# A change to a kernel

A Trainium2 kernel in Tile for eight cores. Each change is traced through the code before it is run; then its result is given, and at the end why.

## The reference

~~~python
import numpy as np
import jax
import jax.numpy as jnp
def _softmax(x, axis=-1):
    return jax.nn.softmax(x, axis=axis)
def _gelu(x):
    return jax.nn.gelu(x, approximate=True)
def _silu(x):
    return jax.nn.silu(x)
def _sigmoid(x):
    return jax.nn.sigmoid(x)
def _layernorm(x, axis=-1, eps=1e-05):
    m = jnp.mean(x, axis=axis, keepdims=True)
    v = jnp.var(x, axis=axis, keepdims=True)
    return (x - m) / jnp.sqrt(v + eps)
def _scatter_add(tgt, idx, src, axis=0):
    return tgt.at[idx].add(src)
def _segment_sum(src, seg, n):
    return jax.ops.segment_sum(src, seg, n)
kernel_name = 'mk_prb_d1_jaxref_r4_4f3c0f'
def setup_float32(seed: int=0):
    np.random.seed(seed)
    _w = jnp.asarray
    def _L0_attn_setup():
        import jax, jax.numpy as jnp
        import numpy as np
        N_HEADS = 16
        MAX_DIST = 64
        key = jax.random.key(0)
        ks = jax.random.split(key, 7)
        B, S, D = (16, 128, 256)
        hd = D // N_HEADS
        num_rel = 2 * MAX_DIST + 1
        s = 0.02
        return {'x': jax.random.normal(ks[0], (B, S, D), dtype=jnp.float32), 'Wq': jax.random.normal(ks[1], (D, D), dtype=jnp.float32) * s, 'Wk': jax.random.normal(ks[2], (D, D), dtype=jnp.float32) * s, 'Wv': jax.random.normal(ks[3], (D, D), dtype=jnp.float32) * s, 'Eq': jax.random.normal(ks[4], (num_rel, hd), dtype=jnp.float32) * s, 'Ek': jax.random.normal(ks[5], (num_rel, hd), dtype=jnp.float32) * s, 'Ev': jax.random.normal(ks[6], (num_rel, hd), dtype=jnp.float32) * s}
    _L0_attn_in = _L0_attn_setup()
    def _L0_ffn_setup():
        import jax, jax.numpy as jnp
        import numpy as np
        NUM_EXPERTS = 8
        NUM_SELECTED = 2
        EXPERT_CAPACITY = 128
        NUM_GROUPS = 8
        def _routing(xg, w_router):
            G, T, H = xg.shape
            logits = jnp.einsum('gth,he->gte', xg, w_router)
            probs = jax.nn.softmax(logits, axis=-1)
            _gate, idx = jax.lax.top_k(probs, NUM_SELECTED)
            idx_kt = jnp.swapaxes(idx, 1, 2).reshape(G, -1)
            expert_mask = jax.nn.one_hot(idx_kt, NUM_EXPERTS, dtype=jnp.int32)
            priority = jnp.cumsum(expert_mask, axis=1) * expert_mask - 1
            priority = priority.reshape(G, NUM_SELECTED, T, NUM_EXPERTS)
            priority = jnp.swapaxes(priority, 1, 2).max(axis=2)
            dispatch = jax.nn.one_hot(priority, EXPERT_CAPACITY, dtype=xg.dtype)
            combine = probs[..., None] * dispatch
            return (dispatch, combine)
        key = jax.random.key(0)
        k1, k2, k3, k4 = jax.random.split(key, 4)
        B, S, H, F = (8, 512, 256, 1024)
        return {'x': jax.random.normal(k1, (B, S, H), jnp.float32), 'w_router': jax.random.normal(k2, (H, NUM_EXPERTS), jnp.float32) * 0.02, 'wi': jax.random.normal(k3, (NUM_EXPERTS, H, F), jnp.float32) * 0.02, 'wo': jax.random.normal(k4, (NUM_EXPERTS, F, H), jnp.float32) * 0.02}
    _L0_ffn_in = _L0_ffn_setup()
    _d = {'L0_attn_x': _L0_attn_in['x'], 'L0_attn_Wq': _L0_attn_in['Wq'], 'L0_attn_Wk': _L0_attn_in['Wk'], 'L0_attn_Wv': _L0_attn_in['Wv'], 'L0_attn_Eq': _L0_attn_in['Eq'], 'L0_attn_Ek': _L0_attn_in['Ek'], 'L0_attn_Ev': _L0_attn_in['Ev'], 'L0_ffn_w_router': _L0_ffn_in['w_router'], 'L0_ffn_wi': _L0_ffn_in['wi'], 'L0_ffn_wo': _L0_ffn_in['wo']}
    _x0 = _d['L0_attn_x']
    _d['L0_attn_x'] = jax.random.normal(jax.random.fold_in(jax.random.key(0), 1), (8, 1024, 256), dtype=_x0.dtype)
    del _x0
    return _d
def reference_float32(L0_attn_x, L0_attn_Wq, L0_attn_Wk, L0_attn_Wv, L0_attn_Eq, L0_attn_Ek, L0_attn_Ev, L0_ffn_w_router, L0_ffn_wi, L0_ffn_wo):
    def _L0_attn_ref(x, Wq, Wk, Wv, Eq, Ek, Ev):
        import jax, jax.numpy as jnp
        import numpy as np
        N_HEADS = 16
        MAX_DIST = 64
        B, S, D = x.shape
        H = N_HEADS
        hd = D // H
        r = jnp.arange(S)
        rel = jnp.clip(r[:, None] - r[None, :], -MAX_DIST, MAX_DIST) + MAX_DIST
        def proj(W):
            return jnp.einsum('bsd,de->bse', x, W).reshape(B, S, H, hd).transpose(0, 2, 1, 3)
        q, k, v = (proj(Wq), proj(Wk), proj(Wv))
        a_q = Eq[rel]
        a_k = Ek[rel]
        a_v = Ev[rel]
        content = jnp.einsum('bhld,bhmd->bhlm', q, k)
        rel_k = jnp.einsum('bhld,lmd->bhlm', q, a_k)
        rel_q = jnp.einsum('bhmd,lmd->bhlm', k, a_q)
        pos_pos = jnp.einsum('lmd,lmd->lm', a_q, a_k)
        scale = 1.0 / hd ** 0.5
        logits = (content + rel_k + rel_q + pos_pos) * scale
        attn = jax.nn.softmax(logits, axis=-1)
        out = jnp.einsum('bhlm,bhmd->bhld', attn, v) + jnp.einsum('bhlm,lmd->bhld', attn, a_v)
        return out.transpose(0, 2, 1, 3).reshape(B, S, D)
    def _L0_ffn_ref(x, w_router, wi, wo):
        import jax, jax.numpy as jnp
        import numpy as np
        NUM_EXPERTS = 8
        NUM_SELECTED = 2
        EXPERT_CAPACITY = 128
        NUM_GROUPS = 8
        def _routing(xg, w_router):
            G, T, H = xg.shape
            logits = jnp.einsum('gth,he->gte', xg, w_router)
            probs = jax.nn.softmax(logits, axis=-1)
            _gate, idx = jax.lax.top_k(probs, NUM_SELECTED)
            idx_kt = jnp.swapaxes(idx, 1, 2).reshape(G, -1)
            expert_mask = jax.nn.one_hot(idx_kt, NUM_EXPERTS, dtype=jnp.int32)
            priority = jnp.cumsum(expert_mask, axis=1) * expert_mask - 1
            priority = priority.reshape(G, NUM_SELECTED, T, NUM_EXPERTS)
            priority = jnp.swapaxes(priority, 1, 2).max(axis=2)
            dispatch = jax.nn.one_hot(priority, EXPERT_CAPACITY, dtype=xg.dtype)
            combine = probs[..., None] * dispatch
            return (dispatch, combine)
        B, S, H = x.shape
        T = B * S // NUM_GROUPS
        xg = x.reshape(NUM_GROUPS, T, H)
        dispatch, combine = _routing(xg, w_router)
        expert_in = jnp.einsum('gth,gtec->gech', xg, dispatch)
        h = jax.nn.gelu(jnp.einsum('gech,ehf->gecf', expert_in, wi))
        expert_out = jnp.einsum('gecf,efh->gech', h, wo)
        out = jnp.einsum('gech,gtec->gth', expert_out, combine)
        return out.reshape(B, S, H)
    x = L0_attn_x
    xn = _layernorm(x, axis=-1)
    x = x + _L0_attn_ref(xn, L0_attn_Wq, L0_attn_Wk, L0_attn_Wv, L0_attn_Eq, L0_attn_Ek, L0_attn_Ev) + _L0_ffn_ref(xn, L0_ffn_w_router, L0_ffn_wi, L0_ffn_wo)
    return x
_drawn_inputs = setup_float32
def setup_float32(seed=0):
    import zlib
    import numpy as np
    out = dict(_drawn_inputs(seed))
    spreads = {}
    factors = {'L0_attn_Wq': 8.0,
     'L0_attn_Wk': 8.0,
     'L0_attn_Wv': 5.299,
     'L0_attn_Eq': 8.0,
     'L0_attn_Ek': 8.0,
     'L0_attn_Ev': 3.396,
     'L0_ffn_w_router': 2.834,
     'L0_ffn_wi': 2.693}
    for name, (base, spread) in spreads.items():
        noise = np.random.default_rng([zlib.crc32(name.encode()), seed]).standard_normal(out[name].shape)
        drawn = base * np.exp(spread * noise) if base else spread * noise
        out[name] = jnp.asarray(drawn.astype(out[name].dtype))
    for name, factor in factors.items():
        out[name] = (out[name] * factor).astype(out[name].dtype)
    return out
def setup_inputs():
    return {k: jnp.asarray(v).astype(jnp.bfloat16) for k, v in setup_float32(0).items()}
def reference(**inputs):
    out = reference_float32(**{k: v.astype(jnp.float32) for k, v in inputs.items()})
    return jax.tree.map(lambda v: v.astype(jnp.bfloat16), out)
~~~

## The kernel

This version passes the check below.

~~~python
import concourse.bass as bass
from concourse import mybir
BF = mybir.dt.bfloat16
F32 = mybir.dt.float32
I32 = mybir.dt.int32
U32 = mybir.dt.uint32
ALU = mybir.AluOpType
ACTF = mybir.ActivationFunctionType
AX = mybir.AxisListType
RW = 32 * 192 + 64
def input_shard_spec():
    return {"L0_attn_x": (("core_a", "core_b", "hbm"), None, None)}
def kernel(tc, ins, outs):
    from contextlib import ExitStack
    nc = tc.nc
    V, S, G, PE = nc.vector, nc.scalar, nc.gpsimd, nc.tensor
    x_d = ins["L0_attn_x"]
    out = outs[0]
    load = [0.0, 0.0]
    def mm(o, lhsT, rhs, start=True, stop=True, par=1):
        n = 1
        for d in rhs.shape[1:]:
            n *= d
        k, m = lhsT.shape[0], 1
        for d in lhsT.shape[1:]:
            m *= d
        load[0] += n * k * m / 16384
        load[1] += max(n * 0.513 / par, 28.5)
        return PE.matmul(o, lhsT=lhsT, rhs=rhs, start=start, stop=stop, skip_group_check=True)
    scr0 = nc.dram_tensor("scr0", [256, 16], BF, kind="Internal")
    scr1 = nc.dram_tensor("scr1", [256, 16], BF, kind="Internal")
    xbuf = nc.dram_tensor("xbuf", [1024, 256], BF, kind="Internal")
    ebuf = nc.dram_tensor("ebuf", [1024, 256], BF, kind="Internal")
    skw = {(g, s): nc.dram_tensor(f"skw{g}{s}", [128, RW], BF, kind="Internal") for g in range(4) for s in "qk"}
    es = ExitStack()
    with es:
        base = es.enter_context(tc.sbuf_pool(name="base", bufs=1))
        lgp = es.enter_context(tc.psum_pool(name="lgp", bufs=2))
        pop = es.enter_context(tc.psum_pool(name="pop", bufs=1))
        msp = es.enter_context(tc.psum_pool(name="msp", bufs=3))
        def bank(name="mb"):
            return msp.tile([128, 512], F32, name=name, tag="mb")
        mo = ExitStack()
        mpool = mo.enter_context(tc.sbuf_pool(name="mpool", bufs=1, side="right"))
        eo_ = ExitStack()
        early = eo_.enter_context(tc.sbuf_pool(name="early", bufs=1, side="right"))
        xt = base.tile([128, 8, 256], BF, name="xt")
        xv = x_d[0].rearrange("(t p) d -> p t d", p=128)
        for c in range(4):
            nc.sync.dma_start(out=xt[:, 2 * c:2 * c + 2, :], in_=xv[:, 2 * c:2 * c + 2, :])
        Er, Eb = {}, {}
        for nm in ("q", "k", "v"):
            d = ins["L0_attn_E" + nm]
            Er[nm] = early.tile([128, 16], BF, name="Er" + nm)
            nc.scalar.dma_start(out=Er[nm][:], in_=d[0:128, :])
            Eb[nm] = early.tile([128, 2, 16], BF, name="Eb" + nm)
            nc.scalar.dma_start(out=Eb[nm][:, 0, :], in_=d[0:1, :].partition_broadcast(128))
            nc.scalar.dma_start(out=Eb[nm][:, 1, :], in_=d[128:129, :].partition_broadcast(128))
        Er1q = early.tile([128, 16], BF, name="Er1q")
        nc.scalar.dma_start(out=Er1q[:], in_=ins["L0_attn_Eq"][1:129, :])
        Wraw = {}
        for nm in ("q", "k", "v"):
            Wraw[nm] = early.tile([128, 2, 256], BF, name="W" + nm)
            nc.sync.dma_start(out=Wraw[nm][:], in_=ins["L0_attn_W" + nm][:, :].rearrange("(k p) e -> p k e", p=128))
        wr = early.tile([128, 2, 8], BF, name="wr")
        nc.sync.dma_start(out=wr[:], in_=ins["L0_ffn_w_router"][:, :].rearrange("(k p) e -> p k e", p=128))
        ident = base.tile([128, 128], BF, name="ident")
        identL = base.tile([128, 128], BF, name="identL")
        identR = base.tile([128, 128], BF, name="identR")
        ones = base.tile([128, 128], BF, name="ones")
        triu = base.tile([128, 128], BF, name="triu")
        anti = base.tile([128, 128], BF, name="anti")
        iota_e = base.tile([128, 8], F32, name="iota_e")
        mneg = {s: base.tile([128, 128], BF, name="mneg" + s) for s in "qk"}
        zero = base.tile([128, 128], BF, name="zero")
        V.memset(ones[:], 1.0)
        V.memset(zero[:], 0.0)
        G.affine_select(out=ident[:], in_=ones[:], pattern=[[-1, 128]], compare_op=ALU.is_equal, fill=0.0,
                        base=0, channel_multiplier=1)
        G.affine_select(out=anti[:], in_=ones[:], pattern=[[1, 128]], compare_op=ALU.is_equal, fill=0.0,
                        base=-127, channel_multiplier=1)
        G.memset(mneg["q"][:], -1.0)
        G.memset(mneg["k"][:], -1.0)
        G.affine_select(out=mneg["q"][:], in_=mneg["q"][:], pattern=[[1, 128]], compare_op=ALU.is_ge, fill=0.0,
                        base=-127, channel_multiplier=1)
        G.affine_select(out=mneg["k"][0:64], in_=mneg["k"][0:64], pattern=[[1, 128]], compare_op=ALU.is_ge, fill=0.0,
                        base=-63, channel_multiplier=1)
        G.affine_select(out=mneg["k"][64:128], in_=mneg["k"][64:128], pattern=[[1, 128]], compare_op=ALU.is_ge,
                        fill=0.0, base=-127, channel_multiplier=1)
        G.affine_select(out=triu[:], in_=ones[:], pattern=[[1, 128]], compare_op=ALU.is_ge, fill=0.0,
                        base=0, channel_multiplier=-1)
        G.iota(iota_e[:], pattern=[[128, 8]], base=0, channel_multiplier=0, allow_small_or_imprecise_dtypes=True)
        V.memset(identL[:], 0.0)
        V.memset(identR[:], 0.0)
        V.tensor_copy(identL[0:64, 0:64], ident[0:64, 0:64])
        V.tensor_copy(identR[64:128, 64:128], ident[64:128, 64:128])
        pidx = base.tile([128, 1], I32, name="pidx")
        pmod = base.tile([128, 1], I32, name="pmod")
        rowc = base.tile([128, 2], F32, name="rowc")
        G.iota(pidx[:], pattern=[[0, 1]], base=0, channel_multiplier=1)
        V.tensor_single_scalar(pmod[:], pidx[:], 31, op=ALU.bitwise_and)
        V.tensor_scalar(rowc[:, 0:1], pmod[:], 17.0, None, op0=ALU.is_equal)
        V.tensor_scalar(rowc[:, 1:2], pmod[:], 16.0, None, op0=ALU.is_equal)
        A = {nm: base.tile([128, 4, 1024], BF, name="A" + nm) for nm in ("q0", "q1", "k0", "k1")}
        Vt = [base.tile([128, 8, 288], BF, name=f"V{i}") for i in range(2)]
        EVT = base.tile([128, 256, 16], BF, name="EVT")
        EVC = base.tile([128, 64, 2, 16], BF, name="EVC")
        OT = base.tile([128, 4, 1024], BF, name="OT")
        OTp = base.tile([128, 4, 1024], BF, name="OTp")
        TK = base.tile([128, 128], BF, name="TK")
        TQ = base.tile([128, 128], BF, name="TQ")
        NB = 2
        bqs = [base.tile([128, 4, 832], BF, name=f"bq{i}") for i in range(NB)]
        bks = [base.tile([128, 4, 832], BF, name=f"bk{i}") for i in range(NB)]
        for b in bks:
            V.memset(b[64:128, :, 0:64], 0.0)
            V.memset(b[0:64, :, 768:832], 0.0)
        pp_ = es.enter_context(tc.sbuf_pool(name="pp_", bufs=3))
        pw_ = es.enter_context(tc.sbuf_pool(name="pw_", bufs=1))
        PW = [{"d": pw_.tile([128, 128, 4, 4, 4], BF, name="PWd"), "c": pw_.tile([128, 64, 4, 4, 4], BF, name="PWc")}, None]
        G.memset(PW[0]["c"][64:128, :, 0], 0.0)
        RVTs = [pw_.tile([128, 64, 16], BF, name=f"RVT{i}") for i in range(2)]
        st_ = ExitStack()
        stp = st_.enter_context(tc.sbuf_pool(name="stp", bufs=1))
        stgs = [stp.tile([128, 64 + 16 * 192], BF, name=f"stg{i}") for i in range(3)]
        for s_ in stgs:
            V.memset(s_[:, 0:64], 0.0)
            V.memset(s_[:, 64:].rearrange("p (n c) -> p n c", c=192)[:, :, 128:192], 0.0)
        for i in range(2):
            V.memset(Vt[i][:, :, 0:272].rearrange("p t (h d) -> p t h d", d=17)[:, :, :, 16:17], 1.0)
            V.memset(Vt[i][:, :, 272:288], 0.0)
        st = early.tile([128, 8, 6], F32, name="st")
        mv = early.tile([128, 8, 2], F32, name="mv")
        rstd = early.tile([128, 8], F32, name="rstd")
        nmr = early.tile([128, 8], F32, name="nmr")
        epst = early.tile([128, 1], F32, name="epst")
        V.memset(epst[:], 1e-5)
        for t in range(8):
            V.bn_stats(st[:, t, :], xt[:, t, :])
            V.bn_aggr(mv[:, t, :], st[:, t, :])
        S.activation(rstd[:], mv[:, :, 1], ACTF.Ln, bias=epst[:])
        S.activation(rstd[:], rstd[:], ACTF.Exp, scale=-0.5)
        V.scalar_tensor_tensor(nmr[:], mv[:, :, 0], -1.0, rstd[:], op0=ALU.mult, op1=ALU.mult)
        xh = mpool.tile([128, 8, 256], BF, name="xh")
        xhT = early.tile([128, 2, 1024], BF, name="xhT")
        xlT = early.tile([128, 2, 1024], BF, name="xlT")
        Wp = {}
        for nm in ("q", "k"):
            Wp[nm] = early.tile([128, 2, 16, 32], BF, name="Wp" + nm)
            G.memset(Wp[nm][:], 0.0)
            for k in range(2):
                G.tensor_copy(Wp[nm][:, k, :, 0:16], Wraw[nm][:, k, :].rearrange("p (h d) -> p h d", d=16))
        Dd = {}
        for nm in ("q", "k", "v"):
            Dd[nm] = early.tile([128, 2, 16], BF, name="D" + nm)
            for i in range(2):
                V.tensor_tensor(Dd[nm][:, i, :], Er[nm][:], Eb[nm][:, i, :], op=ALU.subtract)
        Dq1 = early.tile([128, 16], BF, name="Dq1")
        V.tensor_tensor(Dq1[:], Er1q[:], Eb["q"][:, 0, :], op=ALU.subtract)
        ppt = early.tile([128, 2, 16], F32, name="ppt")
        pdf = early.tile([128, 2, 16], F32, name="pdf")
        ppr = early.tile([128, 2], F32, name="ppr")
        V.tensor_tensor(ppt[:, 0, :], Dd["q"][:, 0, :], Dd["k"][:, 0, :], op=ALU.mult)
        for a, nm in enumerate("qk"):
            V.tensor_tensor(pdf[:, a, :], Eb[nm][:, 1, :], Eb[nm][:, 0, :], op=ALU.subtract)
        V.tensor_tensor(ppt[:, 1, :], pdf[:, 0, :], pdf[:, 1, :], op=ALU.mult)
        V.reduce_sum(ppr[:], ppt[:], axis=AX.X)
        V.tensor_tensor(ppr[:, 0:1], ppr[:, 0:1], ppr[:, 1:2], op=ALU.subtract)
        Ds = early.tile([128, 2, 4, 32], BF, name="Ds")
        V.memset(Ds[:], 0.0)
        V.tensor_copy(Ds[:, 0, :, 0:16], Dd["k"][:, 1:2, :].to_broadcast([128, 4, 16]))
        V.tensor_copy(Ds[:, 1, :, 0:16], Dq1[:].unsqueeze(1).to_broadcast([128, 4, 16]))
        V.tensor_copy(Ds[:, 0, :, 17:18], ppr[:, 0:1].unsqueeze(1).to_broadcast([128, 4, 1]))
        for n, (tab, mov) in enumerate(((TK, anti), (TQ, ident))):
            tp = bank("tp")
            mm(tp[:, 0:128], Ds[:, n, :, :], mov[:])
            V.tensor_copy(tab[:], tp[:, 0:128])
        bvec = base.tile([128, 4], F32, name="bvec")
        bp = bank("bp")
        for a, nm in enumerate(("q", "k")):
            ebs = early.tile([128, 2, 4, 32], BF, name="Ebs" + nm)
            V.memset(ebs[:], 0.0)
            for i in range(2):
                V.tensor_copy(ebs[:, i, :, 0:16], Eb[nm][:, i:i + 1, :].to_broadcast([128, 4, 16]))
                mm(bp[:, 2 * a + i:2 * a + i + 1], ebs[0:1, i, :, :], ones[0:1, 0:1])
        for i in range(2):
            V.tensor_tensor(bvec[:, i:i + 1], bp[:, i:i + 1], rowc[:, 0:1], op=ALU.add)
            V.tensor_tensor(bvec[:, 2 + i:3 + i], bp[:, 2 + i:3 + i], rowc[:, 1:2], op=ALU.subtract)
        for t in range(8):
            V.tensor_scalar(xh[:, t, :], xt[:, t, :], mv[:, t, 0:1], rstd[:, t:t + 1], op0=ALU.subtract, op1=ALU.mult)
        ev = 0
        for hf in range(2):
            for k in range(2):
                tp = bank("tp")
                for tt in range(4):
                    t = hf * 4 + tt
                    mm(tp[:, tt * 128:(tt + 1) * 128], xh[:, t, k * 128:(k + 1) * 128], ident[:])
                (S.copy if k else V.tensor_copy)(xhT[:, k, hf * 512:(hf + 1) * 512], tp[:])
        def proj(g):
            for a, nm in enumerate(("k", "q")):
                b0 = 2 if nm == "k" else 0
                for hf in range(2):
                    pj = bank("pj")
                    for k in range(2):
                        mm(pj[:], Wp[nm][:, k, 4 * g:4 * g + 4, :], xhT[:, k, hf * 512:(hf + 1) * 512], k == 0, k == 1)
                    for i in range(2):
                        dst = A[nm + str(i)][:, g, hf * 512:(hf + 1) * 512]
                        bv = bvec[:, b0 + i:b0 + i + 1]
                        if i == 0:
                            S.activation(dst, pj[:], ACTF.Identity, bias=bv)
                        else:
                            V.tensor_scalar(dst, pj[:], bv, None, op0=ALU.add)
        for g in range(4):
            proj(g)
        for t in range(8):
            pj = bank("pj")
            for k in range(2):
                mm(pj[:, 0:256], xhT[:, k, t * 128:(t + 1) * 128], Wraw["v"][:, k, :], k == 0, k == 1)
            for i in range(2):
                V.tensor_tensor(Vt[i][:, t, 0:272].rearrange("p (h d) -> p h d", d=17)[:, :, 0:16],
                                pj[:, 0:256].rearrange("p (h d) -> p h d", d=16),
                                Eb["v"][:, i:i + 1, :].to_broadcast([128, 16, 16]), op=ALU.add)
        def ev_tables():
            zt = early.tile([128, 16], BF, name="zt")
            V.memset(zt[:], 0.0)
            nc.sync.dma_start(out=scr0[0:128, :], in_=zt[:])
            nc.sync.dma_start(out=scr0[128:256, :], in_=Dd["v"][:, 0, :])
            nc.sync.dma_start(out=scr1[0:128, :], in_=Dd["v"][:, 1, :])
            nc.sync.dma_start(out=scr1[128:256, :], in_=zt[:])
            G.memset(EVC[:], 0.0)
            for i, sc in enumerate((scr0[:, :], scr1[:, :])):
                er = early.tile([128, 128, 16], BF, name="er")
                nc.sync.dma_start(out=er[:], in_=bass.AP(tensor=sc.tensor, offset=sc.offset + 16,
                                                         ap=[[16, 128], [16, 128], [1, 16]]))
                for c4 in range(4):
                    tp = bank("tp")
                    mm(tp[:], anti[:], er[:, c4 * 32:c4 * 32 + 32, :])
                    S.copy(EVT[:, i * 128 + c4 * 32:i * 128 + c4 * 32 + 32, :],
                           tp[:].rearrange("p (c d) -> p c d", d=16))
            G.tensor_copy(EVC[64:128, :, 0, :], EVT[64:128, 192:256, :])
            G.tensor_copy(EVC[0:64, :, 1, :], EVT[0:64, 0:64, :])
        idx = mpool.tile([128, 2, 8], U32, name="idx")
        pk = mpool.tile([128, 2, 8], F32, name="pk")
        zx = mpool.tile([128, 256], BF, name="zx")
        V.memset(zx[:], 0.0)
        nc.sync.dma_start(out=xbuf[:, :].rearrange("(p n) d -> p n d", n=8), in_=zx[:].unsqueeze(1).to_broadcast([128, 8, 256]))
        def router():
            for t2 in range(4):
                tp = bank("tp")
                for tt in range(2):
                    t = t2 * 2 + tt
                    xf = early.tile([128, 256], F32, name="xf", bufs=2)
                    xl = early.tile([128, 256], BF, name="xl", bufs=2)
                    G.tensor_scalar(xf[:], xt[:, t, :], mv[:, t, 0:1], rstd[:, t:t + 1],
                                    op0=ALU.subtract, op1=ALU.mult)
                    G.tensor_tensor(xl[:], xf[:], xh[:, t, :], op=ALU.subtract)
                    for k in range(2):
                        mm(tp[:, k * 256 + tt * 128:k * 256 + (tt + 1) * 128], xl[:, k * 128:(k + 1) * 128], ident[:])
                yield
                V.tensor_copy(xlT[:, :, t2 * 256:(t2 + 1) * 256], tp[:].rearrange("p (k l) -> p k l", k=2))
            yield
            lgs = early.tile([128, 8, 8], F32, name="lgs")
            m8 = early.tile([128, 8, 8], F32, name="m8")
            rp = bank("rp")
            for t in range(8):
                for n, (src, k) in enumerate(((xhT, 0), (xhT, 1), (xlT, 0), (xlT, 1))):
                    mm(rp[:, t * 8:t * 8 + 8], src[:, k, t * 128:(t + 1) * 128], wr[:, k, :], n == 0, n == 3)
            V.tensor_copy(lgs[:], rp[:, 0:64].rearrange("p (t e) -> p t e", e=8))
            for t in range(8):
                V.max(m8[:, t, :], lgs[:, t, :])
            mk = early.tile([128, 2, 8, 8], BF, name="mk")
            for kk in range(2):
                V.tensor_tensor(mk[:, kk], lgs[:], m8[:, :, kk:kk + 1].to_broadcast([128, 8, 8]), op=ALU.is_equal)
            pr = early.tile([128, 8, 8], F32, name="pr")
            ssum = early.tile([128, 8], F32, name="ssum")
            V.tensor_tensor(pr[:], lgs[:], m8[:, :, 0:1].to_broadcast([128, 8, 8]), op=ALU.subtract)
            S.activation(pr[:], pr[:], ACTF.Exp)
            V.reduce_sum(ssum[:], pr[:], axis=AX.X)
            V.reciprocal(ssum[:], ssum[:])
            V.tensor_tensor(pr[:], pr[:], ssum[:].unsqueeze(2).to_broadcast([128, 8, 8]), op=ALU.mult)
            yield
            yield
            cp = bank("cp")
            mkf = mk[:].rearrange("p k t e -> p (k t) e")
            mm(cp[:, 0:128], triu[:], mk[:].rearrange("p k t e -> p (k t e)"), True, False)
            for s in range(15):
                mm(cp[:, (s + 1) * 8:128], ones[:], mkf[:, s:s + 1, :].to_broadcast([128, 15 - s, 8]), False, s == 14)
            cm = early.tile([128, 3, 2, 8, 8], F32, name="cm")
            rd = early.tile([128, 3, 2, 8], F32, name="rd")
            V.tensor_tensor(cm[:, 0], cp[:, 0:128].rearrange("p (k t e) -> p k t e", k=2, t=8), mk[:], op=ALU.mult)
            for kk in range(2):
                V.tensor_tensor(cm[:, 1, kk], mk[:, kk], iota_e[:].unsqueeze(1).to_broadcast([128, 8, 8]), op=ALU.mult)
                V.tensor_tensor(cm[:, 2, kk], mk[:, kk], pr[:], op=ALU.mult)
            V.reduce_sum(rd[:].rearrange("p a k t -> p (a k t)"), cm[:].rearrange("p a k t e -> p (a k t) e"), axis=AX.X)
            V.tensor_copy(pk[:], rd[:, 2])
            ovf = early.tile([128, 2, 8], F32, name="ovf")
            V.tensor_scalar(ovf[:], rd[:, 0], 128.5, 4096.0, op0=ALU.is_gt, op1=ALU.mult)
            V.scalar_tensor_tensor(ovf[:], rd[:, 0], -1.0, ovf[:], op0=ALU.add, op1=ALU.add)
            V.tensor_tensor(idx[:], ovf[:], rd[:, 1], op=ALU.add)
            sent = []
            for kk in range(2):
                for t in range(8):
                    d = G.indirect_dma_start(out=xbuf[:, :], out_offset=bass.IndirectOffsetOnAxis(ap=idx[:, kk, t:t + 1], axis=0),
                                             in_=xh[:, t, :], in_offset=None, bounds_check=1023, oob_is_err=False)
                    for p in sent:
                        tc.declare_no_dep(d.ins, p, reason="every token copy has a slot of its own")
                    sent.append(d.ins)
        wts = {}
        def load_wi(e):
            w = wpool.tile([128, 2, 1024], BF, name="wi")
            nc.sync.dma_start(out=w[:], in_=ins["L0_ffn_wi"][e].rearrange("(k p) f -> p k f", p=128))
            wts["i", e] = w
        def load_wo(e):
            w = wpool.tile([128, 8, 256], BF, name="wo")
            nc.sync.dma_start(out=w[:], in_=ins["L0_ffn_wo"][e].rearrange("(k p) f -> p k f", p=128))
            wts["o", e] = w
        def moe():
            hst = mpool2.tile([128, 4, 8, 128], BF, name="hst")
            gth = mpool2.tile([128, 8, 2, 256], BF, name="gth")
            G.memset(gth[:], 0.0)
            load_wi(0)
            for eb in range(2):
                for e in range(4 * eb, 4 * eb + 4):
                    if e % 4 < 3:
                        load_wi(e + 1)
                    xs = wpool.tile([128, 256], BF, name="xs")
                    nc.sync.dma_start(out=xs[:], in_=xbuf[e * 128:(e + 1) * 128, :])
                    gp = bank("gp")
                    for k in range(2):
                        mm(gp[:, k * 128:(k + 1) * 128], xs[:, k * 128:(k + 1) * 128], ident[:])
                    ein = wpool.tile([128, 2, 128], BF, name="ein")
                    V.tensor_copy(ein[:], gp[:, 0:256].rearrange("p (k c) -> p k c", k=2))
                    yield
                    wi = wts["i", e]
                    for hf in range(2):
                        hp = bank("hp")
                        for ff in range(4):
                            f = hf * 4 + ff
                            for k in range(2):
                                mm(hp[:, ff * 128:(ff + 1) * 128], wi[:, k, f * 128:(f + 1) * 128], ein[:, k, :],
                                   k == 0, k == 1)
                        V.tensor_copy(hst[:, e % 4, hf * 4:hf * 4 + 4, :], hp[:].rearrange("p (f c) -> p f c", f=4))
                        yield
                load_wo(4 * eb)
                for e2 in range(4):
                    S.activation(hst[:, e2], hst[:, e2], ACTF.Gelu_apprx_tanh)
                if eb == 0:
                    load_wi(4)
                for e in range(4 * eb, 4 * eb + 4):
                    if e % 4 < 3:
                        load_wo(e + 1)
                    ep = bank("ep")
                    for f in range(8):
                        mm(ep[:, 0:256], hst[:, e % 4, f, :], wts["o", e][:, f, :], f == 0, f == 7)
                    eo = wpool.tile([128, 256], BF, name="eo")
                    V.tensor_copy(eo[:], ep[:, 0:256])
                    nc.sync.dma_start(out=ebuf[e * 128:(e + 1) * 128, :], in_=eo[:])
                    yield
            for t in range(8):
                for kk in range(2):
                    G.indirect_dma_start(out=gth[:, t, kk, :], out_offset=None, in_=ebuf[:, :],
                                         in_offset=bass.IndirectOffsetOnAxis(ap=idx[:, kk, t:t + 1], axis=0),
                                         bounds_check=1023, oob_is_err=False)
            for t in range(8):
                tm = wpool.tile([128, 256], F32, name="tm")
                V.scalar_tensor_tensor(tm[:], gth[:, t, 0, :], pk[:, 0, t:t + 1], xt[:, t, :], op0=ALU.mult, op1=ALU.add)
                V.scalar_tensor_tensor(xt[:, t, :], gth[:, t, 1, :], pk[:, 1, t:t + 1], tm[:], op0=ALU.mult, op1=ALU.add)
            yield
        stn = [0]
        def tables(g):
            if True:
                for s in "qk":
                    src = A["k0"] if s == "q" else A["q0"]
                    tab = TQ if s == "q" else TK
                    for jp in range(2):
                        stg = stgs[stn[0] % 3]
                        stn[0] += 1
                        for th in range(2):
                            kb = [bank("kb") for _ in range(2)]
                            for tt in range(4):
                                T = th * 4 + tt
                                for jj in range(2):
                                    rows = slice(32 * (2 * jp + jj), 32 * (2 * jp + jj) + 32)
                                    mm(kb[jj][:, tt * 128:(tt + 1) * 128], src[rows, g, 128 * T:128 * T + 128], tab[rows, :], par=2)
                            for jj in range(2):
                                for tt in range(4):
                                    n = 64 + (jj * 8 + th * 4 + tt) * 192
                                    c = 127
                                    V.scalar_tensor_tensor(stg[:, n:n + 128], mneg[s][:],
                                                           kb[jj][:, tt * 128 + c:tt * 128 + c + 1],
                                                           kb[jj][:, tt * 128:tt * 128 + 128], op0=ALU.mult, op1=ALU.add)
                            yield
                        d = skw[g, s]
                        if jp == 0:
                            nc.sync.dma_start(out=d[:, 0:64 + 16 * 192], in_=stg[:])
                        else:
                            nc.sync.dma_start(out=d[:, 64 + 16 * 192:RW], in_=stg[:, 64:])
        def skew(d, p0, j0, nj, T0, nT, d0, n):
            a = d[:, :]
            off = a.offset + p0 * (RW - 1) + 63 + (j0 * 8 + T0) * 192 + d0
            return bass.AP(tensor=a.tensor, offset=off, ap=[[RW - 1, 64], [8 * 192, nj], [192, nT], [1, n]])
        bsel = {}
        def load_b(hf, g):
            i = (hf * 4 + g) % NB
            bsel[hf, g] = (bqs[i], bks[i])
            for s, b in (("q", bqs[i]), ("k", bks[i])):
                d = skw[g, s]
                for h in range(2):
                    ps = slice(64 * h, 64 * h + 64)
                    nc.sync.dma_start(out=b[ps, :, 64 * h:64 * h + 768].rearrange("p j (t c) -> p j t c", c=192),
                                      in_=skew(d, 64 * h, 0, 4, 4 * hf, 4, 64 * h, 192))
                if s == "q" and hf == 0:
                    nc.sync.dma_start(out=b[0:64, :, 768:832], in_=skew(d, 0, 0, 4, 4, 1, 0, 64)[:, :, 0])
                if s == "q" and hf == 1:
                    nc.sync.dma_start(out=b[64:128, :, 0:64], in_=skew(d, 64, 0, 4, 3, 1, 192, 64)[:, :, 0])
        def step(g, hf, T, po, first, last):
            lo = hf * 512
            dl = 128 * T
            Tl = T - 4 * hf
            P = pp_.tile([128, 4, 512], BF, name="P")
            bd = min(max(dl + 64, lo), lo + 512)
            pieces = [(i, a, b) for i, a, b in ((0, lo, bd), (1, bd, lo + 512)) if b > a]
            diag = 0 <= Tl < 4
            left = T > 0 and 1 <= Tl <= 4
            right = T < 7 and -1 <= Tl <= 2
            if diag or left or right:
                bq, bk = bsel[hf, g]
            for pair in range(2):
                lg = lgp.tile([128, 2, 512], F32, name="lg", tag="lg")
                js = [(jj, pair * 2 + jj) for jj in range(2)]
                for jj, j in js:
                    rows = slice(32 * j, 32 * j + 32)
                    for n, (i, a, b) in enumerate(pieces):
                        mm(lg[:, jj, a - lo:b - lo], A[f"k{i}"][rows, g, dl:dl + 128], A[f"q{i}"][rows, g, a:b], n == 0, False, 2)
                for jj, j in js:
                    if diag:
                        o = lg[:, jj, dl - lo:dl - lo + 128]
                        mm(o, ident[:], bq[:, j, 192 * Tl + 64:192 * Tl + 192], False, False)
                        mm(o, bk[:, j, 192 * Tl + 64:192 * Tl + 192], ident[:], False, True)
                    if left:
                        mm(lg[:, jj, dl - 64 - lo:dl - lo], identL[:], bq[:, j, 192 * Tl:192 * Tl + 64], False, False)
                    if right:
                        mm(lg[:, jj, dl + 128 - lo:dl + 192 - lo], identR[:], bq[:, j, 192 * Tl + 192:192 * Tl + 256], False, False)
                for jj, j in js:
                    if left:
                        mm(lg[0:64, jj, dl - 64 - lo:dl - lo], bk[:, j, 192 * Tl:192 * Tl + 64], ident[:, 64:128], False, True)
                    if right:
                        mm(lg[64:128, jj, dl + 128 - lo:dl + 192 - lo], bk[:, j, 192 * Tl + 192:192 * Tl + 256],
                           ident[:, 0:64], False, True)
                S.activation(P[:, pair * 2:pair * 2 + 2, :], lg[:], ACTF.Exp, scale=0.25)
            if diag:
                G.tensor_copy(PW[hf]["d"][:, :, Tl, g, :], P[:, :, dl - lo:dl - lo + 128].rearrange("p j l -> p l j"))
            if left:
                with tc.high_priority():
                    V.tensor_copy(PW[hf]["c"][0:64, :, Tl - 1, g, :], P[0:64, :, dl - 64 - lo:dl - lo].rearrange("p j l -> p l j"))
            if right:
                with tc.high_priority():
                    V.tensor_copy(PW[hf]["c"][64:128, :, Tl + 1, g, :], P[64:128, :, dl + 128 - lo:dl + 192 - lo].rearrange("p j l -> p l j"))
            def pv():
                for j in range(4):
                    h = 4 * g + j
                    for pi, (i, a, b) in enumerate(pieces):
                        mm(po[32 * j:32 * j + 32, a - lo:b - lo], Vt[i][:, T, h * 17:h * 17 + 32],
                           P[:, j, a - lo:b - lo], first and pi == 0, last and not warm[0], 4)
                keep(po, last)
            return pv
        pend = []
        warm = [False]
        def keep(po, last):
            n = 0
            if warm[0]:
                t = load[1] + 220
                while load[0] + 512 * n < 1.1 * max(1850, t + 263 * n) and n < 8:
                    n += 1
                n = max(n, 1 if last else 0)
                for i in range(n):
                    mm(po[:], zero[:], A["q0"][:, 0, 0:512], False, last and i == n - 1)
            load[0] = load[1] = 0.0
        def flush():
            while pend:
                pend.pop(0)()
        def run(hf, g, Ts, partial):
            po = pop.tile([128, 512], F32, name="po")
            lo = hf * 512
            for n, T in enumerate(Ts):
                pv = step(g, hf, T, po, n == 0, n == len(Ts) - 1)
                flush()
                pend.append(pv)
                yield
            def evac():
                with tc.high_priority():
                    if partial:
                        V.tensor_copy(OTp[:, g, lo:lo + 512], po[:])
                    else:
                        V.tensor_tensor(OT[:, g, lo:lo + 512], po[:], OTp[:, g, lo:lo + 512], op=ALU.add)
            pend.append(evac)
        def rel_v(hf):
            RV = OTp[0:64, :, 0:512]
            RVT = RVTs[hf]
            pd = PW[hf]["d"][:].rearrange("p l t g j -> p l (t g j)")
            pc = PW[hf]["c"][:].rearrange("p l t g j -> p l (t g j)")
            for b in range(4):
                rb = bank("rb")
                rv4 = rb[0:64, :].rearrange("p (h i d) -> p h i d", h=2, i=16)
                yield
                for i in range(16):
                    mm(rv4[:, :, i, :], pc[:, b * 16 + i, :], EVC[:, b * 16 + i, :, :], i == 0, False)
                for h in range(2):
                    yield
                    for i in range(16):
                        pl = h * 64 + b * 16 + i
                        mm(rv4[:, h, i, :], pd[:, pl, :], EVT[:, 64 + pl, :], False, h == 1 and i == 15)
                for h in range(2):
                    V.tensor_copy(RV.rearrange("p g (e h b i) -> p h b i g e", h=2, b=4, i=16)[:, h, b],
                                  rv4[:, h].rearrange("p i (g e) -> p i g e", e=4))
                yield
            for dh in range(2):
                tb = bank("tb")
                for d8 in range(8):
                    mm(tb[:, d8 * 64:(d8 + 1) * 64], RV[:, (dh * 8 + d8) // 4, (d8 % 4) * 128:(d8 % 4) * 128 + 128], ident[0:64, 0:64])
                V.tensor_copy(RVT[:, :, dh * 8:dh * 8 + 8], tb[:].rearrange("p (d x) -> p x d", d=8))
                yield
        def finalize(hf, mine, fin):
            RVT = RVTs[hf]
            for tl in range(4):
                t = hf * 4 + tl
                tp = bank("tp")
                for g in range(4):
                    mm(tp[:, g * 128:(g + 1) * 128], OT[:, g, t * 128:(t + 1) * 128], ident[:])
                tv = tp[:].rearrange("p (h d) -> p h d", d=32)
                rc = fin.tile([128, 16, 1], F32, name="rc", bufs=2)
                nm_ = fin.tile([128, 16, 16], F32, name="nm_", bufs=2)
                V.reciprocal(rc[:], tv[:, :, 16:17])
                V.tensor_tensor(nm_[:], tv[:, :, 0:16], RVT[:, tl * 16:(tl + 1) * 16, :], op=ALU.add)
                V.tensor_tensor(nm_[:], nm_[:], rc[:].to_broadcast([128, 16, 16]), op=ALU.mult)
                V.tensor_tensor(mine[:, tl, :], nm_[:].rearrange("p h d -> p (h d)"), xt[:, t, :], op=ALU.add)
                yield
        def send(hf, mine, every):
            with tc.collective(replica_groups=[list(range(8))], shared_outs=[every[:]], sems=1) as cc:
                (recv,) = cc.sems
                cc.remote_dma_broadcast_einops(every[:].rearrange("p r t d -> p r (t d)"),
                                               mine[:].rearrange("p t d -> p (t d)"),
                                               remote_sem=recv, repeat="R p f -> S p R f")
                cc.wait_inc(recv, 16, acquire=[every[:]])
            for r in range(8):
                (nc.sync if r % 2 == 0 else nc.scalar).dma_start(
                    out=out[r, hf * 512:(hf + 1) * 512].rearrange("(t p) d -> p t d", p=128), in_=every[:, r])
        def chain(*gens):
            for gen in gens:
                yield from gen
        def advance(gen, n):
            for _ in range(n):
                if next(gen, "end") == "end":
                    return False
            return True
        ev_tables()
        def drain(gen):
            while advance(gen, 1):
                pass
        def A_(hf, g, partial=True):
            return run(hf, g, (5, 6, 7) if hf == 0 else (0, 1, 2), partial)
        def B_(hf, g, partial=False):
            return run(hf, g, (4, 3, 2, 1, 0) if hf == 0 else (3, 4, 5, 6, 7), partial)
        def kick(n):
            kk = bank("kk")
            for _ in range(n):
                mm(kk[:], ident[:], A["q0"][:, 0, 0:512])
        def fill(main, *gens):
            for _ in main:
                for f in gens:
                    advance(f, 1)
        es.enter_context(tc.manual_schedule(engines={mybir.EngineType.PE}))
        tabs = [tables(g) for g in range(4)]
        tg = chain(*tabs)
        rt = router()
        advance(tg, 2)
        fill(A_(0, 0), tg)
        fill(chain(A_(0, 1), A_(0, 2)), tg, rt)
        load_b(0, 0)
        fill(chain(A_(0, 3), A_(1, 0), A_(1, 1)), tg, rt)
        drain(rt)
        load_b(0, 1)
        eo_.close()
        mpool2 = mo.enter_context(tc.sbuf_pool(name="mpool2", bufs=1, side="right", reuse_waits="tile"))
        wpool = mo.enter_context(tc.sbuf_pool(name="wpool", bufs=2, side="right", reuse_waits="tile"))
        mg = moe()
        warm[0] = True
        kick(10)
        fill(B_(0, 0), tg)
        drain(tabs[2])
        load_b(0, 2)
        fill(B_(0, 1), tg, mg)
        drain(tg)
        load_b(0, 3)
        st_.close()
        pw2 = es.enter_context(tc.sbuf_pool(name="pw2", bufs=1, reuse_waits="tile"))
        PW[1] = {"d": pw2.tile([128, 128, 4, 4, 4], BF, name="PWd1"), "c": pw2.tile([128, 64, 4, 4, 4], BF, name="PWc1")}
        G.memset(PW[1]["c"][0:64, :, 3], 0.0)
        fill(B_(0, 2), mg)
        load_b(1, 0)
        fill(B_(0, 3), mg)
        load_b(1, 1)
        rv0 = rel_v(0)
        rv1 = rel_v(1)
        b = B_(1, 0)
        advance(b, 1)
        fill(b, rv0, mg)
        load_b(1, 2)
        fill(B_(1, 1), rv0, mg)
        load_b(1, 3)
        fill(B_(1, 2, True), rv0, mg)
        drain(rv0)
        drain(mg)
        mo.close()
        fin2 = es.enter_context(tc.sbuf_pool(name="fin2", bufs=1, side="right"))
        mines = [fin2.tile([128, 4, 256], BF, name=f"mine{h}") for h in range(2)]
        everys = [fin2.tile([128, 8, 4, 256], BF, name=f"every{h}") for h in range(2)]
        f0 = finalize(0, mines[0], fin2)
        b = B_(1, 3, True)
        advance(b, 1)
        fill(b, f0)
        drain(f0)
        send(0, mines[0], everys[0])
        fill(chain(A_(1, 2, False), A_(1, 3, False)), rv1, rv1, rv1)
        drain(rv1)
        flush()
        drain(finalize(1, mines[1], fin2))
        send(1, mines[1], everys[1])
~~~

## The check

Each version is built for the chip and then run in the instruction-level simulator with its race detector on. The run must end, and the outputs must be finite and agree with the reference within bounds. A version can fail by a data race, a semaphore race, a deadlock, NaN or inf, wrong values, a read of memory that it has not written, or a refusal by the build. The simulator fills memory that was never written with NaN and refuses most reads of bytes that still belong to an earlier tile. Tile gives a tile its slot at its first write; tiles of one tag take their slots in the order in which the code first writes them, while other ready work may be reordered; a deadlock over slots is found when the kernel is built. The race detector takes semaphore waits and drains, with what follows from them, as order. Queue order serves between TensorE's matmuls and transposes, except in the row-tile case below; on another engine it does not order a compute instruction's write after an earlier compute instruction's read, whatever the distance. It also counts as data races, when nothing orders them, two engines on one PSUM bank and 32-partition quadrant, reads included; two matmuls from different row tiles of one tiling mode into one bank and quadrant; and two Pool instructions in which different Q7 cores both read or both write the same 16 partitions, the cores being counted from each operand's start partition. A wait on an engine's compute instruction covers its earlier compute instructions. Most reads of SBUF or PSUM bytes last written under another tensor's name are refused, padding included.

## Change 1, to the kernel above

~~~diff
--- before.py
+++ after.py
@@ -35,10 +35,16 @@
     es = ExitStack()
     with es:
         base = es.enter_context(tc.sbuf_pool(name="base", bufs=1))
-        lgp = es.enter_context(tc.psum_pool(name="lgp", bufs=2))
+        lgp = es.enter_context(tc.psum_pool(name="lgp", bufs=3))
         pop = es.enter_context(tc.psum_pool(name="pop", bufs=1))
-        msp = es.enter_context(tc.psum_pool(name="msp", bufs=3))
+        msp = es.enter_context(tc.psum_pool(name="msp", bufs=1))
+        early_banks = [0]
         def bank(name="mb"):
+            if early_banks is not None and early_banks and early_banks[0] % 4 < 3:
+                early_banks[0] += 1
+                return lgp.tile([128, 2, 512], F32, name=name, tag="lg")[:, 0, :]
+            if early_banks:
+                early_banks[0] += 1
             return msp.tile([128, 512], F32, name=name, tag="mb")
         mo = ExitStack()
         mpool = mo.enter_context(tc.sbuf_pool(name="mpool", bufs=1, side="right"))
@@ -228,15 +234,21 @@
             nc.sync.dma_start(out=scr1[0:128, :], in_=Dd["v"][:, 1, :])
             nc.sync.dma_start(out=scr1[128:256, :], in_=zt[:])
             G.memset(EVC[:], 0.0)
+            ers = [early.tile([128, 128, 16], BF, name=f"er{i}") for i in range(2)]
             for i, sc in enumerate((scr0[:, :], scr1[:, :])):
-                er = early.tile([128, 128, 16], BF, name="er")
+                er = ers[i]
                 nc.sync.dma_start(out=er[:], in_=bass.AP(tensor=sc.tensor, offset=sc.offset + 16,
                                                          ap=[[16, 128], [16, 128], [1, 16]]))
+            yield
+            for i in range(2):
+                er = ers[i]
                 for c4 in range(4):
+                    yield
                     tp = bank("tp")
                     mm(tp[:], anti[:], er[:, c4 * 32:c4 * 32 + 32, :])
                     S.copy(EVT[:, i * 128 + c4 * 32:i * 128 + c4 * 32 + 32, :],
                            tp[:].rearrange("p (c d) -> p c d", d=16))
+            yield
             G.tensor_copy(EVC[64:128, :, 0, :], EVT[64:128, 192:256, :])
             G.tensor_copy(EVC[0:64, :, 1, :], EVT[0:64, 0:64, :])
         idx = mpool.tile([128, 2, 8], U32, name="idx")
@@ -256,7 +268,7 @@
                     G.tensor_tensor(xl[:], xf[:], xh[:, t, :], op=ALU.subtract)
                     for k in range(2):
                         mm(tp[:, k * 256 + tt * 128:k * 256 + (tt + 1) * 128], xl[:, k * 128:(k + 1) * 128], ident[:])
-                yield
+                yield True
                 V.tensor_copy(xlT[:, :, t2 * 256:(t2 + 1) * 256], tp[:].rearrange("p (k l) -> p k l", k=2))
             yield
             lgs = early.tile([128, 8, 8], F32, name="lgs")
@@ -375,21 +387,19 @@
                     for jp in range(2):
                         stg = stgs[stn[0] % 3]
                         stn[0] += 1
-                        for th in range(2):
-                            kb = [bank("kb") for _ in range(2)]
-                            for tt in range(4):
-                                T = th * 4 + tt
-                                for jj in range(2):
-                                    rows = slice(32 * (2 * jp + jj), 32 * (2 * jp + jj) + 32)
-                                    mm(kb[jj][:, tt * 128:(tt + 1) * 128], src[rows, g, 128 * T:128 * T + 128], tab[rows, :], par=2)
-                            for jj in range(2):
+                        for jj in range(2):
+                            rows = slice(32 * (2 * jp + jj), 32 * (2 * jp + jj) + 32)
+                            for th in range(2):
+                                kb = bank("kb")
+                                for tt in range(4):
+                                    T = th * 4 + tt
+                                    mm(kb[:, tt * 128:(tt + 1) * 128], src[rows, g, 128 * T:128 * T + 128], tab[rows, :])
                                 for tt in range(4):
                                     n = 64 + (jj * 8 + th * 4 + tt) * 192
-                                    c = 127
                                     V.scalar_tensor_tensor(stg[:, n:n + 128], mneg[s][:],
-                                                           kb[jj][:, tt * 128 + c:tt * 128 + c + 1],
-                                                           kb[jj][:, tt * 128:tt * 128 + 128], op0=ALU.mult, op1=ALU.add)
-                            yield
+                                                           kb[:, tt * 128 + 127:tt * 128 + 128],
+                                                           kb[:, tt * 128:tt * 128 + 128], op0=ALU.mult, op1=ALU.add)
+                                yield
                         d = skw[g, s]
                         if jp == 0:
                             nc.sync.dma_start(out=d[:, 0:64 + 16 * 192], in_=stg[:])
@@ -425,14 +435,15 @@
             right = T < 7 and -1 <= Tl <= 2
             if diag or left or right:
                 bq, bk = bsel[hf, g]
-            for pair in range(2):
-                lg = lgp.tile([128, 2, 512], F32, name="lg", tag="lg")
-                js = [(jj, pair * 2 + jj) for jj in range(2)]
-                for jj, j in js:
+            lgs = [lgp.tile([128, 2, 512], F32, name="lg", tag="lg") for _ in range(2)]
+            for n, (i, a, b) in enumerate(pieces):
+                for j in range(4):
                     rows = slice(32 * j, 32 * j + 32)
-                    for n, (i, a, b) in enumerate(pieces):
-                        mm(lg[:, jj, a - lo:b - lo], A[f"k{i}"][rows, g, dl:dl + 128], A[f"q{i}"][rows, g, a:b], n == 0, False, 2)
-                for jj, j in js:
+                    mm(lgs[j // 2][:, j % 2, a - lo:b - lo], A[f"k{i}"][rows, g, dl:dl + 128], A[f"q{i}"][rows, g, a:b],
+                       n == 0, False, 4)
+            def full(pair):
+                for jj in range(2):
+                    j, lg = pair * 2 + jj, lgs[pair]
                     if diag:
                         o = lg[:, jj, dl - lo:dl - lo + 128]
                         mm(o, ident[:], bq[:, j, 192 * Tl + 64:192 * Tl + 192], False, False)
@@ -441,13 +452,20 @@
                         mm(lg[:, jj, dl - 64 - lo:dl - lo], identL[:], bq[:, j, 192 * Tl:192 * Tl + 64], False, False)
                     if right:
                         mm(lg[:, jj, dl + 128 - lo:dl + 192 - lo], identR[:], bq[:, j, 192 * Tl + 192:192 * Tl + 256], False, False)
-                for jj, j in js:
+            def half(pair):
+                for jj in range(2):
+                    j, lg = pair * 2 + jj, lgs[pair]
                     if left:
                         mm(lg[0:64, jj, dl - 64 - lo:dl - lo], bk[:, j, 192 * Tl:192 * Tl + 64], ident[:, 64:128], False, True)
                     if right:
                         mm(lg[64:128, jj, dl + 128 - lo:dl + 192 - lo], bk[:, j, 192 * Tl + 192:192 * Tl + 256],
                            ident[:, 0:64], False, True)
-                S.activation(P[:, pair * 2:pair * 2 + 2, :], lg[:], ACTF.Exp, scale=0.25)
+            full(0)
+            half(0)
+            S.activation(P[:, 0:2, :], lgs[0][:], ACTF.Exp, scale=0.25)
+            half(1)
+            full(1)
+            S.activation(P[:, 2:4, :], lgs[1][:], ACTF.Exp, scale=0.25)
             if diag:
                 G.tensor_copy(PW[hf]["d"][:, :, Tl, g, :], P[:, :, dl - lo:dl - lo + 128].rearrange("p j l -> p l j"))
             if left:
@@ -502,11 +520,10 @@
             for b in range(4):
                 rb = bank("rb")
                 rv4 = rb[0:64, :].rearrange("p (h i d) -> p h i d", h=2, i=16)
-                yield
                 for i in range(16):
                     mm(rv4[:, :, i, :], pc[:, b * 16 + i, :], EVC[:, b * 16 + i, :, :], i == 0, False)
                 for h in range(2):
-                    yield
+                    yield True
                     for i in range(16):
                         pl = h * 64 + b * 16 + i
                         mm(rv4[:, h, i, :], pd[:, pl, :], EVT[:, 64 + pl, :], False, h == 1 and i == 15)
@@ -553,8 +570,13 @@
                 if next(gen, "end") == "end":
                     return False
             return True
-        ev_tables()
+        early_banks.clear()
         def drain(gen):
+            if held[0] is not None and held[0] is not gen:
+                while held[0] is not None:
+                    piece(held[0])
+            if held[0] is gen:
+                held[0] = None
             while advance(gen, 1):
                 pass
         def A_(hf, g, partial=True):
@@ -568,28 +590,36 @@
         def fill(main, *gens):
             for _ in main:
                 for f in gens:
-                    advance(f, 1)
+                    piece(f)
+        held = [None]
+        def piece(f):
+            if held[0] is None or held[0] is f:
+                held[0] = f if next(f, None) is True else None
         es.enter_context(tc.manual_schedule(engines={mybir.EngineType.PE}))
         tabs = [tables(g) for g in range(4)]
         tg = chain(*tabs)
         rt = router()
-        advance(tg, 2)
-        fill(A_(0, 0), tg)
-        fill(chain(A_(0, 1), A_(0, 2)), tg, rt)
+        et = ev_tables()
+        advance(et, 1)
+        advance(tg, 1)
+        fill(A_(0, 0), tg, tg)
+        fill(A_(0, 1), tg, tg, rt)
+        fill(chain(A_(0, 2), A_(0, 3)), tg, tg, rt)
         load_b(0, 0)
-        fill(chain(A_(0, 3), A_(1, 0), A_(1, 1)), tg, rt)
+        fill(chain(A_(1, 0), A_(1, 1)), tg, tg, rt, et)
         drain(rt)
+        drain(et)
         load_b(0, 1)
         eo_.close()
         mpool2 = mo.enter_context(tc.sbuf_pool(name="mpool2", bufs=1, side="right", reuse_waits="tile"))
         wpool = mo.enter_context(tc.sbuf_pool(name="wpool", bufs=2, side="right", reuse_waits="tile"))
         mg = moe()
         warm[0] = True
-        kick(10)
-        fill(B_(0, 0), tg)
+        kick(8)
+        fill(B_(0, 0), tg, tg)
         drain(tabs[2])
         load_b(0, 2)
-        fill(B_(0, 1), tg, mg)
+        fill(B_(0, 1), tg, tg)
         drain(tg)
         load_b(0, 3)
         st_.close()
~~~

### Trace

**Step 1. The diff, in order.**
- Pools: `lgp` goes from 2 to 3 slots of two banks, `msp` from 3 to 1. `bank()` takes tag "lg" for three calls of four until `early_banks.clear()`.
- `ev_tables` becomes a generator. `er` becomes `er0` and `er1`.
- Router: the first `yield` becomes `yield True`.
- `tables`: loop order is now jj, then th. One `kb` at a time, with a `yield` inside both loops.
- `step`: two "lg" tiles at once, content for four heads first, then `full`/`half`, then two Exps.
- `rel_v`: one yield dropped, the others become `yield True`.
- `held`, `piece` and `drain`: one generator can block the others.
- Main sequence: new fills with `tg, tg`, `kick(8)`, and `mg` left out of one fill.

**Step 2. PSUM total and the view from `bank`.** 3*2 + 1 + 1 = 8 banks, exactly the eight that the Trainium skill's PSUM page gives. The early `bank` returns `[:, 0, :]`, a [128, 512] view of one bank. Its users slice or rearrange it and read only columns that matmuls wrote. `early_banks.clear()` makes the list falsy, so later calls reach `msp`. That closes.

**Step 3. SBUF growth.** `er0` and `er1` add 4096 bytes. Base is about 104352, `pp_` 12288, `pw_` 28672, `stp` 18816, `mpool` 4736 and `early` about 32256, in all about 201120. That is under about 208 KiB by more than 11 KiB.

**Step 4. Row tiles in one bank.** Do four heads collide in `step`? Head j writes `lgs[j // 2][:, j % 2, ...]`: j=0 and 1 take the two banks of the first tile, j=2 and 3 those of the second. Each bank sees one 32-row tile, then full-row matmuls. In `tables` each `kb` has fixed `rows`; the next `kb` needs the slot released by the Vector reads. No conflict.

**Step 5. Accumulation bits.** For T=5, hf=0 there is one piece with start. With two pieces, n=0 starts and clears the bank, and n=1 writes other columns where the bits are clear, so it overwrites. `half(1)` before `full(1)` only reorders additions; `stop` changes nothing in the data. The pieces cover 512 columns, so Exp reads written data.

**Step 6. One `msp` slot with PE in code order.** Can a held bank block the queue? The router returns True with `tp` unread. `piece` then lets only `rt` run, and its next call emits the copy before the next `bank`. `rel_v` returns True while `rb` is open, and `mg` stays blocked. `main` uses only `lgp` and `pop`. `drain(rt)`, `drain(et)` and `drain(rv0)` run with nothing else held. The lg tag needs two of three slots per step, and the earlier Exps depend only on earlier work. No cycle appears.

**Step 7. Is each skew table written before `load_b` reads it?** `tables(g)` yields 2 (s) * 2 (jp) * 2 (jj) * 2 (th) = 16 times. The last `nc.sync.dma_start(out=d[:, 64 + 16 * 192:RW], in_=stg[:, 64:])` comes after the 16th yield, so it is emitted on the 17th advance. Table 0 therefore needs 17 advances of `tg`, and table 1 needs 33.

Count to `load_b(0, 0)`:
- `advance(tg, 1)`: 1.
- `fill(A_(0, 0), tg, tg)`: three trips of two, total 7.
- `fill(A_(0, 1), tg, tg, rt)`: trip one gives two, total 9, then `rt` returns True. Trips two and three advance only `rt`, which has now made three calls.
- `fill(chain(A_(0, 2), A_(0, 3)), tg, tg, rt)`: trip one is `rt` call 4 (True). Trip two is call 5, which reaches the plain `yield` and frees the hold. Trips three to six give tg eight advances, total 17.

`load_b(0, 0)` finds table 0 complete with none to spare. That one holds.

**Step 8. The same count to `load_b(0, 1)`.** `rt` made calls 6, 7 and 8 in trips three, four and five, and ended. `fill(chain(A_(1, 0), A_(1, 1)), tg, tg, rt, et)` has 3 + 3 = 6 trips, since hf=1 gives `(0, 1, 2)`. Nothing is held, so tg gains 12, total 29. `drain(rt)` and `drain(et)` do not touch tg. Then `load_b(0, 1)` runs.

Advance 29 is the 13th yield of `tabs[1]`. Yields 1 to 8 are s="q". Yields 9 to 12 are s="k", jp=0, whose DMA is emitted on the 13th advance. Yield 13 is s="k", jp=1, jj=0, th=0. So `skw1k[:, 3136:6208]` has no writer in the code so far.

`load_b(0, 1)` nevertheless reads `skew(d, 64 * h, 0, 4, 4 * hf, 4, 64 * h, 192)` for all four j. Heads j=2 and 3 begin at 64 + 16*192, the missing half. The write is emitted later, during `fill(B_(0, 0), tg, tg)`, so Tile can order it only after this read.

Did the old text have the same gap? It had 8 yields per table, and table 1 needed 17 advances. It had 2 + 3 + 6 + 9 = 20 there. The gap is new.

**Step 9. Where the unwritten bytes go.** DRAM tensor `skw1k` is "Internal" and nothing fills it beforehand, so the simulator's fill there is NaN. The DMA brings it into `bks[1]` for j=2 and 3. `B_(0, 1)` starts at T=4 and meets T=3, where diag is true: `mm(o, bk[:, j, 192 * Tl + 64:192 * Tl + 192], ident[:], False, True)` takes NaN as an operand. NaN enters `lg`, Exp keeps it, and P, `po` and OT carry it to the output.

**Step 10. Remaining loads.** `fill(B_(0, 0), tg, tg)` brings tg to 39, past table 1. `drain(tabs[2])` finishes table 2 before `load_b(0, 2)`, and `drain(tg)` precedes `load_b(0, 3)`. `load_b(1, 1)` reads table 1 complete. `et` is drained before `eo_.close()`, and EVT is written before `rel_v`. Only `load_b(0, 1)` is early.

**Step 11. Weighing.** The read of step 8 comes before its write in the code on every schedule, so the fault is certain. It is no race, since the later write is ordered after the read by dependency. The remaining doubt is the label: a refused read of never-written memory, or the NaN that the fill makes of it. DRAM bytes belong to no earlier tile, so the DMA should copy the fill and NaN should show in the work of `B_(0, 1)`. The forecast is a failure by NaN, with the refused read as the second possibility.

Verdict before the run: it produces NaN or inf (chance of passing: 4 in 100).

### Result

The version produced NaN or inf.

~~~text
concourse.bass_interp.WorkerFailure: Worker process crashed during simulation: 1 (exit code 1), 2 (exit code 1), 3 (exit code 1), 4 (exit code 1), 5 (exit code 1), 6 (exit code 1), 7 (exit code 1), 8 (exit code 1)
Worker 1 raised bass_rust.NonfiniteError: skw1k has 96224 nan elements, 48.94205729166667%
(The other workers' errors are in this exception's `raised`, and on stderr.)
~~~

## Trying a fix

Step 8 found it: `load_b(0, 1)` runs at advance 29 of the 33 that table 1 needs. The message's 48.94% is 96224 of the 196608 elements in one `skew` read: half, 98304, less 2080 written ones below column 3136. Table 1 must be finished first; steps 7 and 10 clear the other loads.

~~~diff
--- before.py
+++ after.py
@@ -610,4 +610,5 @@
         drain(rt)
         drain(et)
+        drain(tabs[1])
         load_b(0, 1)
         eo_.close()
~~~

The new line emits the last three groups of table 1 and the missing DMA before the read, so the read depends on the write. Nothing is held there, and `tg` moves on to `tabs[2]` when it finds `tabs[1]` exhausted, as it already does after `drain(tabs[2])`. No tile or pool is added. The later text, with held generators, one `msp` slot and reordered head matmuls, has not run past the NaN and is the remaining risk. Chance of passing: 88 in 100.

The patched version passed the check.

The run confirms that finishing `tabs[1]` before `load_b(0, 1)` lets the version pass the check; on a chip it was not run. The patch cures the fault, since `skw1k` is wholly written in the code before its read. It gives up spreading the last four advances of table 1 over the trips of `fill(B_(0, 0), tg, tg)`. An equal place is the head of `load_b`, draining the tables up to `g`.

## Why change 1 failed

Tile orders by traced accesses: a read waits for writes that the code has already emitted, never for one emitted later. That follows from the order of the code. That the unwritten bytes read as NaN comes from the check's text.

On a chip (not run) the load would fetch whatever `skw1k` held before, and the relative terms of heads 2 and 3 of group 1 would be wrong. This harms a run.

The trace in hindsight. The forecast was right, by the real cause. Step 8 decided it, with the count of step 7; recounted, both hold.

Step 1 is false on `rel_v`: "the others become `yield True`". Only the yield in the `h` loop does; the two after the copies stay plain. Its order for `step` is loose: the first Exp stands between `half(0)` and `half(1)`. Neither slip touches the verdict.

Step 11 is false in "NaN should show in the work of `B_(0, 1)`". The message reports the read of `skw1k` itself, in `load_b`, so step 9's path onward was not reached.

Step 11's doubt between a refused read and NaN is settled: the unwritten DRAM was reported as NaN. The patched version passed, so the later text that step 6 and step 10 cleared hid no second fault that the check finds.

To carry over. When a change alters how many yields a generator has or when it may advance, recount its advances up to each consumer of its output, and check that the last write, often after the last yield, is emitted before that read.
